# Key-sum for the linear-attention mix moved from per-tile TensorE products to a running GpSimd accumulator with one closing matmul

A Trainium2 kernel in raw Bass, reviewed for correctness before it was run.

## The reference

~~~python
import numpy as np
import jax
import jax.numpy as jnp
def _softmax(x, axis=-1):
    return jax.nn.softmax(x, axis=axis)
def _gelu(x):
    return jax.nn.gelu(x, approximate=True)
def _silu(x):
    return jax.nn.silu(x)
def _sigmoid(x):
    return jax.nn.sigmoid(x)
def _layernorm(x, axis=-1, eps=1e-05):
    m = jnp.mean(x, axis=axis, keepdims=True)
    v = jnp.var(x, axis=axis, keepdims=True)
    return (x - m) / jnp.sqrt(v + eps)
def _scatter_add(tgt, idx, src, axis=0):
    return tgt.at[idx].add(src)
def _segment_sum(src, seg, n):
    return jax.ops.segment_sum(src, seg, n)
kernel_name = 'mk_gps_d1_gnn_r32_d725ef'
def setup_inputs(seed: int=0):
    np.random.seed(seed)
    _w = jnp.asarray
    def _rec_inputs():
        import jax
        import jax.numpy as jnp
        _gk = jax.random.key(seed)
        x = 0.0001755 + 0.9998 * jax.random.normal(jax.random.fold_in(_gk, 1), (3125, 256), jnp.float32)
        src = jax.random.randint(jax.random.fold_in(_gk, 2), (50000,), 0, 3125, jnp.int32)
        dst = jnp.minimum((3125 * jax.random.uniform(jax.random.fold_in(_gk, 3), (50000,)) ** 2.0).astype(jnp.int32), 99999)
        _o = jnp.argsort(dst, stable=True)
        src = src[_o]
        dst = dst[_o]
        edge_attr_64 = jax.random.uniform(jax.random.fold_in(_gk, 11), (50000, 64), jnp.float32, 0.0, 1)
        return (x, src, dst, edge_attr_64)
    x, src, dst, edge_attr_64 = _rec_inputs()
    def _L0_gnn_setup():
        import jax, jax.numpy as jnp
        import numpy as np
        N, E, HID, NRBF = (10000, 10000, 256, 64)
        key = jax.random.key(seed)
        ks = jax.random.split(key, 12)
        def lin(k, fin, fout):
            bound = 1.0 / np.sqrt(fin)
            kw, kb = jax.random.split(k)
            W = jax.random.uniform(kw, (fin, fout), jnp.float32, -bound, bound)
            b = jax.random.uniform(kb, (fout,), jnp.float32, -bound, bound)
            return (W, b)
        W1, b1 = lin(ks[0], NRBF, HID)
        W2, b2 = lin(ks[1], HID, HID)
        U1, c1 = lin(ks[2], 2 * HID, HID)
        U2, c2 = lin(ks[3], HID, HID)
        h = jax.random.normal(ks[4], (N, HID), jnp.float32)
        edge_index = jax.random.randint(ks[5], (2, E), 0, N, jnp.int64)
        rbf = jax.random.uniform(ks[6], (E, NRBF), jnp.float32)
        return {'h': h, 'edge_index': edge_index, 'rbf': rbf, 'W1': W1, 'b1': b1, 'W2': W2, 'b2': b2, 'U1': U1, 'c1': c1, 'U2': U2, 'c2': c2}
    _L0_gnn_all = _L0_gnn_setup()
    _L0_gnn_in = {k: v for k, v in _L0_gnn_all.items() if k in ('W1', 'b1', 'W2', 'b2', 'U1', 'c1', 'U2', 'c2')}
    del _L0_gnn_all
    def _L0_mix_setup():
        import jax, jax.numpy as jnp
        import numpy as np
        import math
        EMBED = 256
        HEADS = 4
        HEAD_DIM = EMBED // HEADS
        OUT_DIM = 256
        LN_EPS = 1e-05
        def _qkv_init(key):
            spread = math.sqrt(3.0 / EMBED)
            gain, delta = (0.01, 0.01)
            w = jax.random.uniform(key, (EMBED, EMBED), minval=-spread, maxval=spread) * gain
            return w + delta * jnp.eye(EMBED, dtype=w.dtype)
        def _layer_norm(x, g, b):
            mu = jnp.mean(x, axis=-1, keepdims=True)
            var = jnp.mean(jnp.square(x - mu), axis=-1, keepdims=True)
            return (x - mu) * jax.lax.rsqrt(var + LN_EPS) * g + b
        def _split_heads(x, B, S):
            return x.reshape(B, S, HEADS, HEAD_DIM).transpose(0, 2, 1, 3)
        key = jax.random.key(seed)
        ks = jax.random.split(key, 6)
        seq = jax.random.normal(ks[0], (4, 256, EMBED), dtype=jnp.float32)
        wq = _qkv_init(ks[1])
        wk = _qkv_init(ks[2])
        wv = _qkv_init(ks[3])
        bound = 1.0 / math.sqrt(EMBED)
        wo = jax.random.uniform(ks[4], (OUT_DIM, EMBED), minval=-bound, maxval=bound)
        bo = jax.random.uniform(ks[5], (OUT_DIM,), minval=-bound, maxval=bound)
        ln_k_g = jnp.ones((HEAD_DIM,), jnp.float32)
        ln_k_b = jnp.zeros((HEAD_DIM,), jnp.float32)
        ln_v_g = jnp.ones((HEAD_DIM,), jnp.float32)
        ln_v_b = jnp.zeros((HEAD_DIM,), jnp.float32)
        return {'seq': seq, 'wq': wq, 'wk': wk, 'wv': wv, 'wo': wo, 'bo': bo, 'ln_k_g': ln_k_g, 'ln_k_b': ln_k_b, 'ln_v_g': ln_v_g, 'ln_v_b': ln_v_b}
    _L0_mix_all = _L0_mix_setup()
    _L0_mix_in = {k: v for k, v in _L0_mix_all.items() if k in ('wq', 'wk', 'wv', 'wo', 'bo', 'ln_k_g', 'ln_k_b', 'ln_v_g', 'ln_v_b')}
    del _L0_mix_all
    def _L0_ffn_setup():
        import jax, jax.numpy as jnp
        import numpy as np
        D_MODEL = 256
        N_EXPERTS = 16
        HIDDEN = 512
        SCALE = 0.02
        key = jax.random.key(seed)
        ks = jax.random.split(key, 5)
        x = jax.random.normal(ks[0], (4, 256, D_MODEL), dtype=jnp.float32)
        gate_w = jax.random.normal(ks[1], (D_MODEL, N_EXPERTS), dtype=jnp.float32) * SCALE
        gate_b = jnp.zeros((N_EXPERTS,), dtype=jnp.float32)
        w1 = jax.random.normal(ks[2], (N_EXPERTS, D_MODEL, HIDDEN), dtype=jnp.float32) * SCALE
        w2 = jax.random.normal(ks[3], (N_EXPERTS, D_MODEL, HIDDEN), dtype=jnp.float32) * SCALE
        w3 = jax.random.normal(ks[4], (N_EXPERTS, HIDDEN, D_MODEL), dtype=jnp.float32) * SCALE
        return {'x': x, 'gate_w': gate_w, 'gate_b': gate_b, 'w1': w1, 'w2': w2, 'w3': w3}
    _L0_ffn_all = _L0_ffn_setup()
    _L0_ffn_in = {k: v for k, v in _L0_ffn_all.items() if k in ('gate_w', 'gate_b', 'w1', 'w2', 'w3')}
    del _L0_ffn_all
    return {'x': x, 'src': src, 'dst': dst, 'edge_attr_64': edge_attr_64, 'L0_gnn_W1': _L0_gnn_in['W1'], 'L0_gnn_b1': _L0_gnn_in['b1'], 'L0_gnn_W2': _L0_gnn_in['W2'], 'L0_gnn_b2': _L0_gnn_in['b2'], 'L0_gnn_U1': _L0_gnn_in['U1'], 'L0_gnn_c1': _L0_gnn_in['c1'], 'L0_gnn_U2': _L0_gnn_in['U2'], 'L0_gnn_c2': _L0_gnn_in['c2'], 'L0_mix_wq': _L0_mix_in['wq'], 'L0_mix_wk': _L0_mix_in['wk'], 'L0_mix_wv': _L0_mix_in['wv'], 'L0_mix_wo': _L0_mix_in['wo'], 'L0_mix_bo': _L0_mix_in['bo'], 'L0_mix_ln_k_g': _L0_mix_in['ln_k_g'], 'L0_mix_ln_k_b': _L0_mix_in['ln_k_b'], 'L0_mix_ln_v_g': _L0_mix_in['ln_v_g'], 'L0_mix_ln_v_b': _L0_mix_in['ln_v_b'], 'L0_ffn_gate_w': _L0_ffn_in['gate_w'], 'L0_ffn_gate_b': _L0_ffn_in['gate_b'], 'L0_ffn_w1': _L0_ffn_in['w1'], 'L0_ffn_w2': _L0_ffn_in['w2'], 'L0_ffn_w3': _L0_ffn_in['w3']}
def reference(x, src, dst, edge_attr_64, L0_gnn_W1, L0_gnn_b1, L0_gnn_W2, L0_gnn_b2, L0_gnn_U1, L0_gnn_c1, L0_gnn_U2, L0_gnn_c2, L0_mix_wq, L0_mix_wk, L0_mix_wv, L0_mix_wo, L0_mix_bo, L0_mix_ln_k_g, L0_mix_ln_k_b, L0_mix_ln_v_g, L0_mix_ln_v_b, L0_ffn_gate_w, L0_ffn_gate_b, L0_ffn_w1, L0_ffn_w2, L0_ffn_w3):
    import jax
    import jax.numpy as jnp
    def _L0_gnn_ref(h, edge_index, rbf, W1, b1, W2, b2, U1, c1, U2, c2):
        import jax, jax.numpy as jnp
        import numpy as np
        N, E, HID, NRBF = (10000, 10000, 256, 64)
        src, dst = (edge_index[0], edge_index[1])
        gate = jax.nn.sigmoid(jax.nn.silu(rbf @ W1 + b1) @ W2 + b2)
        msg = gate * h[src]
        aggr = jax.ops.segment_sum(msg, dst, num_segments=h.shape[0])
        upd = jax.nn.silu(jnp.concatenate([h, aggr], axis=-1) @ U1 + c1) @ U2 + c2
        return h + upd
    def _L0_mix_ref(seq, wq, wk, wv, wo, bo, ln_k_g, ln_k_b, ln_v_g, ln_v_b):
        import jax, jax.numpy as jnp
        import numpy as np
        import math
        EMBED = 256
        HEADS = 4
        HEAD_DIM = EMBED // HEADS
        OUT_DIM = 256
        LN_EPS = 1e-05
        def _qkv_init(key):
            spread = math.sqrt(3.0 / EMBED)
            gain, delta = (0.01, 0.01)
            w = jax.random.uniform(key, (EMBED, EMBED), minval=-spread, maxval=spread) * gain
            return w + delta * jnp.eye(EMBED, dtype=w.dtype)
        def _layer_norm(x, g, b):
            mu = jnp.mean(x, axis=-1, keepdims=True)
            var = jnp.mean(jnp.square(x - mu), axis=-1, keepdims=True)
            return (x - mu) * jax.lax.rsqrt(var + LN_EPS) * g + b
        def _split_heads(x, B, S):
            return x.reshape(B, S, HEADS, HEAD_DIM).transpose(0, 2, 1, 3)
        B, S, _ = seq.shape
        q = _split_heads(seq @ wq.T, B, S)
        k = _split_heads(seq @ wk.T, B, S)
        v = _split_heads(seq @ wv.T, B, S)
        k = _layer_norm(k, ln_k_g, ln_k_b)
        v = _layer_norm(v, ln_v_g, ln_v_b)
        kv = jnp.einsum('bhsd,bhse->bhde', k, v) / S
        ga = jnp.einsum('bhsd,bhde->bhse', q, kv)
        ga = ga.transpose(0, 2, 1, 3).reshape(B, S, EMBED)
        return ga @ wo.T + bo
    def _L0_ffn_ref(x, gate_w, gate_b, w1, w2, w3):
        import jax, jax.numpy as jnp
        import numpy as np
        D_MODEL = 256
        N_EXPERTS = 16
        HIDDEN = 512
        SCALE = 0.02
        n_experts = w1.shape[0]
        logits = jnp.einsum('bsd,de->bse', x, gate_w) + gate_b
        probs = jax.nn.softmax(logits, axis=-1)
        top_probs, top_idx = jax.lax.top_k(probs, 2)
        top_probs = top_probs / jnp.sum(top_probs, axis=-1, keepdims=True)
        dispatch = jnp.sum(jax.nn.one_hot(top_idx, n_experts, dtype=x.dtype) * top_probs[..., None], axis=-2)
        h1 = jnp.einsum('bsd,edh->bseh', x, w1)
        h2 = jnp.einsum('bsd,edh->bseh', x, w2)
        hidden = jax.nn.silu(h1) * h2
        expert_out = jnp.einsum('bseh,eho->bseo', hidden, w3)
        return jnp.einsum('bseo,bse->bso', expert_out, dispatch)
    edge_index = jnp.stack([src, dst])
    xn = _layernorm(x, axis=-1)
    x = x + _L0_gnn_ref(xn, edge_index, edge_attr_64, L0_gnn_W1, L0_gnn_b1, L0_gnn_W2, L0_gnn_b2, L0_gnn_U1, L0_gnn_c1, L0_gnn_U2, L0_gnn_c2) + _L0_mix_ref(xn[None], L0_mix_wq, L0_mix_wk, L0_mix_wv, L0_mix_wo, L0_mix_bo, L0_mix_ln_k_g, L0_mix_ln_k_b, L0_mix_ln_v_g, L0_mix_ln_v_b)[0]
    x = x + _L0_ffn_ref(_layernorm(x, axis=-1)[None], L0_ffn_gate_w, L0_ffn_gate_b, L0_ffn_w1, L0_ffn_w2, L0_ffn_w3)[0]
    return x
_drawn_inputs = setup_inputs
def setup_inputs(seed=0):
    import zlib
    import numpy as np
    out = dict(_drawn_inputs(seed))
    spreads = {'L0_mix_ln_k_g': (1.0, 0.6),
     'L0_mix_ln_k_b': (0.0, 0.8),
     'L0_mix_ln_v_g': (1.0, 0.6),
     'L0_mix_ln_v_b': (0.0, 0.8),
     'L0_ffn_gate_b': (0.0, 0.8)}
    factors = {'edge_attr_64': 8.0,
     'L0_gnn_W1': 7.81,
     'L0_gnn_b1': 8.0,
     'L0_gnn_W2': 7.594,
     'L0_gnn_b2': 27.245,
     'L0_gnn_c1': 8.0,
     'L0_gnn_c2': 3.126,
     'L0_mix_wq': 8.0,
     'L0_mix_wk': 8.0,
     'L0_mix_wv': 8.0,
     'L0_mix_wo': 8.0,
     'L0_mix_bo': 3.091,
     'L0_ffn_gate_w': 7.388,
     'L0_ffn_w1': 6.792,
     'L0_ffn_w2': 6.72,
     'L0_ffn_w3': 6.709}
    for name, (base, spread) in spreads.items():
        noise = np.random.default_rng([zlib.crc32(name.encode()), seed]).standard_normal(out[name].shape)
        drawn = base * np.exp(spread * noise) if base else spread * noise
        out[name] = jnp.asarray(drawn.astype(out[name].dtype))
    for name, factor in factors.items():
        out[name] = (out[name] * factor).astype(out[name].dtype)
    return out
~~~

## The kernel before

This version passed the check below.

Parts that the change does not touch are left out, as marked.

~~~python
import concourse.bass as bass
import concourse.mybir as mybir
from contextlib import ExitStack
f32 = mybir.dt.float32
f32r = mybir.dt.float32r
bf16 = mybir.dt.bfloat16
i32 = mybir.dt.int32
ALU = mybir.AluOpType
ACT = mybir.ActivationFunctionType
X = mybir.AxisListType.X
P = 128
N, D, E, RB = 3125, 256, 50000, 64
DC = D // P
NT = -(-N // P)
NP = NT * P
LAST = N - (NT - 1) * P
EG = 512
ET = EG // P
NG = -(-E // EG)
EP = NG * EG
W = 96
FW = 2 * W
NW = -(-NP // FW)
AW = NW * FW
FAR = 1 << 20
HEADS, HD = 4, 64
NX, HF = 16, 512
HC = HF // P
SB = 256
CHUNKS = ((0, 6), (6, 12), (12, 16), (16, 20), (20, NT))
NB = -(-NT // 2)
XN2AT = {3: (0, 2), 4: (2, 4), 5: (4, 6), 6: (6, 8), 7: (8, 10), 8: (10, 12), 9: (12, 14), 10: (14, 18), 11: (18, 20)}
RCUT = (0, 6, 12, NT)
XN2B = 4
TCUT = (0, 6, 12, 18, NT)
NTC = len(TCUT) - 1
TAILB = (6, 7, 0, 1)
RBANK = (2, 3, 4)
XCUT = (0, 2, 4, 10, 16, NT - 1)
KLAG = 9
KVCUT = (0, 6, 12, 18, 22, NT)
XB = 4
HB = 4
CAPB = (2 * N - NX) // SB + NX
CAPB += CAPB % 2
LOWP = (2 * N - 1) // (2 * SB)
NS = CAPB * SB // P
PARTS = ((0, 0), (0, 1), (1, 0))
EPS = 1e-5
MAGIC = 1597463007.0
# ... lines 51 to 72 left out
def gps_layer(nc, x_d, src_d, dst_d, first_d, rbf_d, W1_d, b1_d, W2_d, b2_d, U1_d, c1_d, U2_d, c2_d,
              wq_d, wkvT_d, woT_d, bo_d, kg_d, kb_d, vg_d, vb_d, gw_d, gb_d, w1_d, w2_d, w3_d, out_d):
    xn_d = nc.dram_tensor("xn_rows", (NP, D), f32).ap()
    XW = D + 2
    xn2_d = nc.dram_tensor("xn2_rows", (NP, XW), f32).ap()
    ctx = ExitStack()
    with ctx:
        def sb(name, shape, dt=f32):
            return ctx.enter_context(nc.sbuf_tensor(name, shape, dt))
        def sem(name):
            return ctx.enter_context(nc.semaphore(name))
        ident = sb("ident", [P, P])
        ones = sb("ones", [P, P])
        before = sb("before", [P, P])
        iota = sb("iota", [P, FW])
# ... lines 88 to 117 left out
        M = wkv[:, :, 0:D]
# ... lines 119 to 129 left out
        EV = DC * AW
        th = [part(big, EV + ET * D * i, ET, D) for i in range(2)]
        hgx = sb("hgx", [P, 2 * ET * D])
        r_v, r_u, r_w = (part(hgx, 1536 + 64 * i, 48) for i in range(3))
        xn = [sb(f"xn{i}", [P, D])[:, :] for i in range(2)] + [part(hgx, 512 + D * i, D) for i in range(2)]
        hg = [part(big, EV + ET * D * (2 + i), ET, D) for i in range(2)] + \
             [part(hgx, ET * D * i, ET, D) for i in range(2)]
        msg = [part(big, EV + ET * D * (4 + i), ET, D) for i in range(2)]
        fr = sb("fr", [P, 12 * 1024], f32r)
# ... lines 139 to 141 left out
        W2s = [part(fr, 5632 + DC * D * k, DC, D) for k in range(2)]
        U1s = [part(fr, 6656 + 1024 * k, 2 * DC, D) for k in range(2)]
        UMs = [part(fr, 8704 + 1024 * k, 2 * DC, D) for k in range(2)]
        xns = [[part(fr, 512 * (2 * i + k), DC, 2 * P) for k in range(2)] for i in range(2)]
        ags = [[part(fr, 2048 + 512 * (2 * i + k), DC, 2 * P) for k in range(2)] for i in range(2)]
        sts = [[part(fr, (4096, 10752)[i] + 512 * k, DC, 2 * P) for k in range(2)] for i in range(2)]
        ws = [[part(fr, 1024 * (2 * r + k), 4, D) for k in range(2)] for r in range(3)]
        xTs = [[part(fr, 6144 + 512 * (2 * i + k), DC, SB) for k in range(2)] for i in range(2)]
        hids = [[part(fr, 8192 + HC * SB * (2 * i + k), HC, SB) for k in range(2)] for i in range(2)]
        srcs = sb("srcs", [P, NG * ET], i32)
        dstf = sb("dstf", [P, NG * ET])
        rel = sb("rel", [P, NG * ET])
        dsti = rel[:, :].bitcast(i32)
        basef = sb("basef", [P, NG])
        basei = sb("basei", [P, NG], i32)
        left_p = sb("left_p", [P, 1])
        flag = sb("flag", [P, 1], i32)
        rbf = [sb(f"rbf{i}", [P, EG]) for i in range(2)]
        cover = rbf[1][:, 0:NG * ET]
        below = rbf[0][:, 0:NG * ET]
        h1f = sb("h1f", [P, DC, EG])
        oh = [sb(f"oh{i}", [P, ET, FW]) for i in range(2)]
        idx = [sb(f"idx{i}", [P, ET], i32) for i in range(2)]
        sq = [h1f[:, i, :] for i in range(2)]
        oflat = [oh[i][:, :, :].rearrange("p s w -> p (s w)") for i in range(2)]
        xt2 = [oflat[i % 2][:, i // 2 * D:(i // 2 + 1) * D].rearrange("p (c q) -> p c q", c=DC) for i in range(4)]
        khs = [oflat[i][:, 0:2 * (P + 2)].rearrange("p (j c) -> p j c", j=2) for i in range(2)]
        vhs = [oflat[i][:, 2 * (P + 2):2 * (P + 2) + D] for i in range(2)]
        hflat = h1f[:, :, :].rearrange("p c e -> p (c e)")
        MX = EV + ET * D * 5
        kvt = part(big, MX, DC, P)
        kv_t = part(big, MX + 256, DC, P)
        kv_r = part(big, MX + 512, DC, P)
        A1 = part(big, MX + 512, DC, D)
        kv_s = v_b[:, 0:DC]
        sst = [part(hflat, 512 * i, DC, 2 * P) for i in range(2)]
        lg = part(big, EV, NT, NX)
        ohk = part(big, EV + 400, NT, 2, NX)
        t_b = part(big, EV + 1200, NT, 2, NX)
        me, cu = ([part(big, EV + 2000 + 448 * k + NX * (a + r), NX, b - a + 1)
                   for r, (a, b) in enumerate(zip(RCUT, RCUT[1:]))] for k in range(2))
        mask = [part(big, EV + 2896 + 112 * min(r, 1) * 1, NX, b - a + 1)
                for r, (a, b) in enumerate(((0, 6), (12, NT)))]
        t_a = part(big, EV + 3232, 8, NX)
        tcmp = part(big, EV + 3360, CAPB, NX)
        tops = part(big, EV + 4000, 2, NT)
        c_e = part(big, EV + 4064, NX)
        cend = part(big, EV + 4080, NX)
        off = part(big, EV + 4096, NX)
        texp_f = part(big, EV + 4112, CAPB)
        rank = part(big, EV + 4160, NT, 2).bitcast(i32)
        slo = part(big, EV + 4224, NT, 2).bitcast(i32)
        shi = part(big, EV + 4288, NT, 2).bitcast(i32)
        hsel = part(big, EV + 4352, NT, 2)
        hif = part(big, EV + 4416, NT, 2)
        nmr = part(big, EV + 4480, NT)
        marks = lambda mem, at, n: part(mem, at, n).bitcast(bf16)
# ... lines 199 to 206 left out
        lastp = sb("lastp", [P, 1], i32)
        wts = part(hgx, 64, NT, 2)
        exw = part(hgx, 128 + 3 * NS, NT)
        tab = part(hgx, 128, NS).bitcast(i32)
        dest = part(hgx, 128 + NS, NS).bitcast(i32)
        wslot = part(hgx, 128 + 2 * NS, NS)
        tf = [part(big, EV + 128 * i, NS) for i in range(2)]
        kth = part(big, EV + 256, NS, 2)
        w_own = part(hgx, 8, 2, 2)
        sloti = [part(big, EV + 448 + 96 * i, NS).bitcast(i32) for i in range(3)]
        upto = wq[:, 0, 0:P]
        wst = [[part(big, 1024 * (2 * r + i), 4, D) for i in range(2)] for r in range(3)]
        xfl = xnT[:, :, :].rearrange("p c n -> p (c n)")
        tA = [marks(xnT[:, k, :], 0, NT * P // 2).rearrange("p (t l) -> p t l", l=P) for k in range(2)]
        xs = [part(hgx, 512 + 2 * XW * i, 2, XW) for i in range(2)]
        gate = [part(xfl, 1024 + 512 * i, 512) for i in range(2)]
        hidf = [part(xfl, 2048 + 512 * i, 2, SB) for i in range(2)]
        ys = [part(xfl, 3072 + 512 * i, 2, D) for i in range(2)]
        ps = ctx.enter_context(nc.psum_tensor("ps", [P, 8, 512], f32))
        s_par = sem("params_in")
        s_wkv = sem("wkv_in")
        s_cen = sem("wkv_centred")
        s_x = [sem(f"x_in{i}") for i in range(len(XCUT))]
        s_cb = sem("node_biases_in")
        s_edge = sem("edge_tables_in")
        s_src = sem("src_in")
        s_const = sem("constants_made")
        s_pc = sem("pool_steps")
        s_xpad = sem("x_padding_zeroed")
        s_dve = sem("vector_steps")
        s_wsum = sem("wkv_heads_summed")
        s_left = sem("uncovered_marked")
        s_xn = sem("xn_made")
        s_xnst = [sem(f"xn_stored{i}") for i in range(XB)]
        s_tp = sem("xn_transposed")
        s_xt = sem("xt_copied")
        s_kv = sem("kv_projected")
        s_kvd = sem("kv_drained")
        s_sq = sem("squares_summed")
        s_kvr = sem("kv_rstd_made")
        s_kh = sem("k_scaled")
        s_vh = sem("v_scaled")
        s_khp = sem("kv_summed")
        s_mx = sem("mix_products")
        s_mv = sem("mix_vector")
        s_rbf = [sem(f"rbf_in{i}") for i in range(2)]
        s_whi = sem("edge_weights_high")
        s_wlow = sem("edge_weights_low")
        s_rhi = sem("rbf_high")
        s_rlo = sem("rbf_low")
        s_hhi = sem("edge_hidden_high")
        s_hlo = sem("edge_hidden_low")
        s_w1 = sem("edge_w1_done")
        s_silu = sem("edge_silu_done")
        s_w2 = sem("edge_w2_done")
        s_zb = sem("edge_bias_added")
        s_th = sem("edge_tanh_done")
        s_turn = sem("gather_turn")
        s_hg = [sem(f"src_rows_in{i}") for i in range(HB)]
        s_msg = sem("messages_made")
        s_sc = sem("messages_scattered")
        s_aggz = sem("aggregate_zeroed")
        s_agg = sem("window_added")
        s_cov = sem("uncovered_counted")
        s_flag = sem("flag_ready")
        s_gnn = sem("aggregate_done")
        s_xcb = sem("x_plus_biases")
        s_uhi = sem("update_weights_high")
        s_ulo = sem("update_weights_low")
        s_nhi = sem("node_operands_high")
        s_nlo = sem("node_operands_low")
        s_ux = sem("xn_parts_done")
# ... lines 279 to 328 left out
        NPAR = 21
        @block.sync
        def _(sp):
# ... lines 332 to 391 left out
            def load_w(i, p, first=False):
                e = sp.value_load(texp[0:1, ds(i, 1)], min_val=0, max_val=NX - 1)
                for r in range(3):
# ... lines 395 to 401 left out
                    else:
                        sp.dma_start(wst[r][p], w3_d[ds(e, 1), :, :].rearrange("e (c p) h -> p (e c) h", p=P))\
                            .then_inc(s_win[r][p], 16)
            load_w(0, 0, True)
            load_w(1, 1, True)
            sp.wait_ge(s_texp, 2)
            end = last_pair(sp, lastp)
# ... lines 409 to 412 left out
            for p in range(2):
                sp.wait_ge(s_yst[p], 32 * end + 32)
            sp.sem_inc(s_out, 1)
            sp.wait_ge(s_out, 1)
        @block.gpsimd
        def _(pool):
            made = [0]
            def link(ins):
                made[0] += 1
                ins.then_inc(s_pc, 1)
                pool.wait_ge(s_pc, made[0])
            pool.memset(x[:, NT - 1, :], 0.0).then_inc(s_xpad, 1)
            link(pool.memset(ident[:, :], 0.0))
            link(pool.affine_select(out=ident[:, :], in_=ident[:, :], compare_op=ALU.not_equal, fill=1.0,
                                    base=0, pattern=[[-1, P]], channel_multiplier=1))
            link(pool.memset(ones[:, :], 1.0))
            link(pool.affine_select(out=before[:, :], in_=ones[:, :], compare_op=ALU.is_gt, fill=0.0,
                                    base=0, pattern=[[1, P]], channel_multiplier=-1))
            link(pool.iota(iota[:, :], [[1, FW]], base=0, channel_multiplier=0,
                           allow_small_or_imprecise_dtypes=True))
            link(pool.iota(tile_of[:, :, :], [[1, NT], [0, 2]], base=0, channel_multiplier=0,
                           allow_small_or_imprecise_dtypes=True))
            link(pool.iota(row_of[:, :], [[1, 2]], base=1, channel_multiplier=2,
                           allow_small_or_imprecise_dtypes=True))
            link(pool.affine_select(out=valid[:, :], in_=ones[:, 0:1], compare_op=ALU.is_gt, fill=0.0,
                                    base=LAST, pattern=[[0, 1]], channel_multiplier=-1))
            for p in range(2):
                link(pool.memset(khs[p][:, :, P:P + 2], 1.0))
            link(pool.iota(spare[:, :], [[0, CAPB], [P, SB // P]], base=NP, channel_multiplier=1,
                           allow_small_or_imprecise_dtypes=True))
            pool.sem_inc(s_const, 1)
            def low(halves, of):
                return pool.tensor_tensor(halves[1], of, halves[0].bitcast(f32), ALU.subtract)
            def add_biases(t):
                pool.wait_ge(s_xn, t + 1)
                pool.tensor_tensor(x[:, t, :], x[:, t, :], cb[:, 0, :], ALU.add).then_inc(s_xcb, 1)
            def scale_v(t):
                pool.wait_ge(s_kvr, t + 1)
                pool.wait_ge(s_khp, t + 1)
                pool.tensor_tensor(vhs[t % 2].rearrange("p (h d) -> p h d", d=HD),
                                   kvc[:, t, D:2 * D].rearrange("p (h d) -> p h d", d=HD),
                                   kvr[:, t * 8 + 4:t * 8 + 8].unsqueeze(2).to_broadcast([P, 4, HD]), ALU.mult)\
                    .then_inc(s_vh, 1)
            def centre_wkv():
                pool.wait_ge(s_wsum, 1)
                heads = wkv[:, :, :].rearrange("p c (h d) -> p (c h) d", d=HD)
                link(pool.tensor_scalar(v_p[:, :], v_p[:, :], 1.0 / HD, None, ALU.mult))
                pool.tensor_tensor(heads, heads, v_p[:, :].unsqueeze(2).to_broadcast([P, DC * 8, HD]), ALU.subtract)\
                    .then_inc(s_cen, 1)
            def edge_tables():
                pool.wait_ge(s_edge, 32)
                g = lambda ap: ap.rearrange("p (g s) -> p g s", s=ET)
                pool.tensor_copy(dstf[:, :], dsti)
                link(pool.tensor_copy(basef[:, :], basei[:, :]))
                link(pool.tensor_scalar(basef[:, :], basef[:, :], 0.0, float(AW - W), ALU.max, ALU.min))
                pool.tensor_copy(basei[:, :], basef[:, :])
                link(pool.tensor_tensor(g(rel[:, :]), g(dstf[:, :]),
                                        basef[:, :].unsqueeze(2).to_broadcast([P, NG, ET]), ALU.subtract))
                pool.tensor_scalar(cover, rel[:, :], 0.0, None, ALU.is_ge)
                link(pool.tensor_scalar(below, rel[:, :], float(W), None, ALU.is_lt))
                link(pool.tensor_tensor(cover, cover, below, ALU.mult))
            def edges_left():
                link(pool.tensor_scalar(dstf[:, :], dstf[:, :], 1.0, None, ALU.add))
                link(pool.tensor_tensor(cover, dstf[:, :], cover, ALU.mult))
                link(pool.tensor_tensor(dstf[:, :], dstf[:, :], cover, ALU.subtract))
                link(pool.tensor_scalar(dstf[:, :], dstf[:, :], -1.0, None, ALU.add))
                pool.tensor_scalar(cover, dstf[:, :], 0.0, None, ALU.is_ge)
                link(pool.tensor_scalar(below, dstf[:, :], float(N), None, ALU.is_lt))
                pool.tensor_tensor(cover, cover, below, ALU.mult).then_inc(s_left, 1)
            centre_wkv()
            pool.wait_ge(s_cb, 32)
            link(pool.tensor_tensor(cb[:, 0, :], cb[:, 0, :], cb[:, 1, :], ALU.add))
            edge_tables()
            edges_left()
            for t in range(NT):
                scale_v(t)
                add_biases(t)
            for p in range(XB):
                pool.wait_ge(s_xnst[p], 16 * ((NT + XB - 1 - p) // XB))
            pool.wait_ge(s_src, 16)
            def edges(n0):
                for i in range(NG):
                    pool.wait_ge(s_msg, n0 + max(i + 1, HB))
                    if type(n0) is not int:
                        pool.sem_inc(s_turn, 1)
                    for s in range(ET):
                        col = i * ET + s
                        pool.indirect_dma_start(hg[i % HB][:, s, :], None, xn_d[:, :],
                                                bass.IndirectOffsetOnAxis(srcs[:, col:col + 1], 0))\
                            .then_inc(s_hg[i % HB], 16)
            pool.wait_ge(s_kh, NT)
            pool.wait_ge(s_flag, 1)
            left = pool.value_load(flag[0:1, 0:1], min_val=0, max_val=E)
            edges(0)
            with pool.If(left > 0):
                with pool.Fori(0, NW) as w:
                    edges((w + 1) * NG)
            def node_low(v, q, n=2):
                for k, (halves, src) in enumerate(((xns[q], xnT), (ags[q], agg))):
                    pool.wait_ge(s_nhi, v * 2 + k + 1)
                    last = low([h[:, :, 0:n * P] for h in halves], src[:, :, ds(v * 2 * P, n * P)])
                last.then_inc(s_nlo, 1)
            def silu_low(v, q, n=2):
                pool.wait_ge(s_shi, v + 1)
                low([h[:, :, 0:n * P] for h in sts[q]], sst[q][:, :, 0:n * P]).then_inc(s_slo, 1)
# ... lines 518 to 587 left out
        def _(act):
# ... lines 589 to 603 left out
            def clear(u):
                a, b = u * 2 * D, min((u + 1) * 2 * D, EV)
                if a >= EV:
                    return
                act.wait_ge(s_kh, u + 1)
                act.wait_ge(s_vh, u + 1)
                last = act.copy(big[:, a:b], before[:, 0:1].to_broadcast([P, b - a]))
# ... lines 611 to 744 left out
            act.activation(exw[:, :], exw[:, :], ACT.Exp).then_inc(s_ex, 1)
            act.activation(hgx[:, 0:1], before[:, 0:1], ACT.Silu)
            for c in range(NTC):
                act.wait_ge(s_eq, c + 1)
# ... lines 749 to 785 left out
            def block_steps(i, j, p, jn, last=False):
# ... lines 787 to 802 left out
                if not last:
                    w_high(1, i + 1, jn, 1 - p)
            w_high(0, 0, 0, 0, True)
            slots_high(0, 0)
            w_high(1, 0, 0, 0, True)
            block_steps(0, 0, 0, 0)
            block_steps(1, 0, 1, 1)
# ... lines 810 to 817 left out
            block_steps(end * 2, end, 0, end)
            block_steps(end * 2 + 1, end, 1, end + 1, last=True)
            copy_y(end * 2 + 1, end, 1)
        @block.vector
        def _(dve):
# ... lines 823 to 844 left out
                if t >= nb:
                    dve.wait_ge(stored[t % nb], t // nb * 16)
                    dve.wait_ge(used, t - nb + 3)
                dve.tensor_scalar(xn[t % nb], x[:, t, :], mv[:, t, 0:1], rstd[:, t:t + 1],
                                  ALU.subtract, ALU.mult).then_inc(ready, 1)
            def sum_sq(t, p):
                dve.wait_ge(s_kvd, t + 3)
                dve.tensor_reduce(ssq[:, t * 8:t * 8 + 8], sq[p].rearrange("p (h d) -> p h d", d=HD), X, ALU.add)\
                    .then_inc(s_sq, 1)
            def kv_batch(k):
                a, b = KVCUT[k], KVCUT[k + 1]
                return a, b, kvr[:, a * 8:b * 8], r_v[:, 0:(b - a) * 8], r_u[:, 0:(b - a) * 8], r_w[:, 0:(b - a) * 8]
            def kv_seed(k):
                a, b, y, v, u, w = kv_batch(k)
                dve.wait_ge(s_sq, b + 2)
                link(dve.tensor_scalar(v, ssq[:, a * 8:b * 8], EPS, None, ALU.add))
                link(dve.tensor_scalar(u.bitcast(i32), v.bitcast(i32), 1, None, ALU.arith_shift_right))
                link(dve.tensor_scalar(y.bitcast(i32), u.bitcast(i32), -1.0, MAGIC, ALU.mult, ALU.add))
            def kv_step(k, i):
                a, b, y, v, u, w = kv_batch(k)
                link(dve.tensor_tensor(u, y, y, ALU.mult))
                link(dve.scalar_tensor_tensor(w, u, -0.5, v, ALU.mult, ALU.mult))
                link(dve.scalar_tensor_tensor(y, w, 1.5, y, ALU.add, ALU.mult))
                if i == 2:
                    dve.sem_inc(s_kvr, b - a)
            def scale_k(t, p):
                dve.wait_ge(s_kvr, t + 1)
                dve.wait_ge(s_khp, t + 1)
                dve.tensor_tensor(khs[p][:, :, 0:P].rearrange("p j (h d) -> p j h d", d=HD),
                                  kvc[:, t, 0:D].rearrange("p (j h d) -> p j h d", j=2, d=HD),
                                  kvr[:, t * 8:t * 8 + 4].rearrange("p (j h) -> p j h", j=2).unsqueeze(3)
                                  .to_broadcast([P, 2, 2, HD]), ALU.mult).then_inc(s_kh, 1)
            def rbf_low(n0, i, p):
                dve.wait_ge(s_rhi, n0 + i + 1)
                q = slice(RB, P)
                dve.tensor_tensor(rbs[p][q, :], rbf[p][q, :], rbs[p][q, :].bitcast(f32), ALU.subtract)\
                    .then_inc(s_rlo, 1)
            def h1_low(n0, i, p):
                dve.wait_ge(s_hhi, n0 + i + 1)
                dve.tensor_tensor(h1s[p][1], h1f[:, :, :], h1s[p][0].bitcast(f32), ALU.subtract).then_inc(s_hlo, 1)
            dve.sem_inc(s_sq, 2)
            dve.sem_inc(s_rlo, 2)
            dve.sem_inc(s_hlo, 1)
            dve.sem_inc(s_zb, 4)
            dve.sem_inc(s_msg, HB)
            dve.sem_inc(s_agg, 2)
            dve.wait_ge(s_const, 1)
            def get_x(t):
                if t in XCUT:
                    dve.wait_ge(s_x[XCUT.index(t)], 16)
                return stats(t)
            for t in range(4):
                last = get_x(t)
            dve.wait_ge(s_wkv, 16)
            dve.tensor_reduce(v_p[:, :], wkv[:, :, :].rearrange("p c (h d) -> p (c h) d", d=HD), X, ALU.add)\
                .then_inc(s_wsum, 1)
            link(last)
# ... lines 902 to 950 left out
            def mix_kv():
                dve.wait_ge(s_kh, NT)
                dve.wait_ge(s_vh, NT)
                link(dve.memset(kvt, 0.0))
                dve.wait_ge(s_mx, 1)
                both = lambda ap: ap.unsqueeze(1).to_broadcast([P, DC, P])
                dve.tensor_copy(kv_s, ps[:, 4:6, P:P + 1].rearrange("p c n -> p (c n)"))
# ... lines 958 to 970 left out
            def mix_a1():
                dve.wait_ge(s_mx, 2)
                link(dve.tensor_copy(A1, ps[:, 4, :].rearrange("p (c n) -> p c n", c=DC)))
                dve.sem_inc(s_mv, 1)
            def mix_m():
                dve.wait_ge(s_mx, 3)
                link(dve.tensor_scalar(M, ps[:, 5, :].rearrange("p (c n) -> p c n", c=DC), 1.0 / N, None, ALU.mult))
                for c in range(DC):
# ... lines 979 to 1171 left out
            link(dve.tensor_copy(c_e, c_i[:, :]))
            link(dve.tensor_tensor_scan(cend, ones[:, 0:NX], c_e, 0.0, ALU.mult, ALU.add))
            link(dve.tensor_tensor(off, cend, c_e, ALU.subtract))
            def experts(a, b):
# ... lines 1176 to 1277 left out
            block_steps(end * 2, 0)
            block_steps(end * 2 + 1, 1, last=True)
        @block.tensor
        def _(pe):
            mm = pe.matmul
            pe.sem_inc(s_uo, 2)
            pe.sem_inc(s_ux, 2)
            pe.wait_ge(s_const, 1)
            pe.sem_inc(s_tp, 2)
            pe.sem_inc(s_kv, 2)
            def transpose_xn(t, p, bank, ready, made, copied=None, buf=None):
                pe.wait_ge(made, t + 1)
                if copied is not None:
                    pe.wait_ge(*copied)
                of = xn[p if buf is None else buf]
                for c in range(DC):
                    last = pe.transpose(ps[:, bank + p, c * P:(c + 1) * P], of[:, c * P:(c + 1) * P], ident[:, :])
                last.then_inc(ready, 1)
            def project(t):
                pe.wait_ge(s_xt, t + 1)
                pe.wait_ge(s_kvd, t + 1)
                for c in range(DC):
                    last = mm(ps[:, 2 + t % 2, :], xnT[:, c, t * P:(t + 1) * P], wkv[:, c, :],
                              start=c == 0, stop=c == DC - 1)
                last.then_inc(s_kv, 1)
            pe.sem_inc(s_khp, 2)
            def sum_kv(t, p, start=False, stop=False):
                pe.wait_ge(s_kh, t + 1)
                pe.wait_ge(s_vh, t + 1)
                for c in range(DC):
                    mm(ps[:, 4 + c, 0:P + 1], vhs[p][:, c * P:(c + 1) * P], khs[p][:, c, 0:P + 1], start=start, stop=stop)
                mm(ps[:, 6, 0:D].rearrange("p (c d) -> p c d", c=DC), ones[:, :], khs[p][:, :, 0:P],
                   start=start, stop=stop).then_inc(s_khp, 1)
            transpose_xn(0, 0, 0, s_tp, s_xn)
            transpose_xn(1, 1, 0, s_tp, s_xn)
            pe.wait_ge(s_cen, 1)
            def next_xn(t):
                if t < NT:
                    transpose_xn(t, t % 2, 0, s_tp, s_xn, (s_xt, t - 1), t % XB)
            pe.sem_inc(s_w1, 4)
            pe.sem_inc(s_w2, 4)
            pe.sem_inc(s_sc, 2)
            def up(n0, i, p):
                pe.wait_ge(s_rlo, n0 + i + 3)
                pe.wait_ge(s_silu, (n0 + i) * 2 + 4)
                for m in range(DC):
                    for k in range(2):
                        last = mm(ps[:, m, :], W1s[k][:, m * P:(m + 1) * P], rbs[p], start=k == 0, stop=k == 1)
                    last.then_inc(s_w1, 1)
            for t in range(NT):
                if t > 0:
                    next_xn(t + 2)
                project(t)
                if t == 0:
                    next_xn(2)
                if t >= KLAG:
                    sum_kv(t - KLAG, (t - KLAG) % 2, start=t == KLAG)
                if t == 16:
                    pe.wait_ge(s_cov, 1)
                    mm(ps[:, 7, 0:1], ones[:, :], left_p[:, :], start=True, stop=True).then_inc(s_cov, 1)
            for t in range(NT - KLAG, NT):
                sum_kv(t, t % 2, stop=t == NT - 1)
                if t == NT - 3:
                    pe.wait_ge(s_wlow, 1)
                    up(0, 0, 0)
            pe.wait_ge(s_khp, NT + 2)
            pe.sem_inc(s_mx, 1)
            def mix_a1():
                pe.wait_ge(s_mv, 1)
                for c in range(DC):
                    last = mm(ps[:, 4, c * D:(c + 1) * D], kvt[:, c, :], woT[:, c, :], start=True, stop=True)
                last.then_inc(s_mx, 1)
                pe.wait_ge(s_flag, 1)
            def mix_m():
                pe.wait_ge(s_mv, 2)
                for m in range(DC):
                    for c in range(DC):
                        last = mm(ps[:, 5, m * D:(m + 1) * D], wq[:, c, m * P:(m + 1) * P], A1[:, c, :],
                                  start=c == 0, stop=c == DC - 1)
                last.then_inc(s_mx, 1)
            def edges(n0, h0, w_n, mix=(nothing, nothing)):
                def gates(i, p):
                    pe.wait_ge(s_hlo, n0 + i + 2)
                    for s in range(ET):
                        if s % 2 == 0:
                            pe.wait_ge(s_zb, (n0 + i) * 2 + s // 2 + 1)
                        for c in range(DC):
                            for a, b in PARTS:
                                last = mm(ps[:, 2 + 4 * p + s // 2, (s % 2) * D:(s % 2 + 1) * D],
                                          h1s[p][a][:, c, s * P:(s + 1) * P], W2s[b][:, c, :],
                                          start=c == 0 and (a, b) == PARTS[0], stop=c == DC - 1 and (a, b) == PARTS[-1])
                        if s % 2:
                            last.then_inc(s_w2, 1)
                def scatter(i, p):
                    pe.wait_ge(s_msg, n0 + i + HB + 1)
                    pe.wait_ge(s_agg, n0 + i + 1)
                    for c in range(DC):
                        for s in range(ET):
                            last = mm(ps[:, 4 + p, c * w_n:(c + 1) * w_n], msg[p][:, s, c * P:(c + 1) * P],
                                      oh[p][:, s, 0:w_n], start=s == 0, stop=s == ET - 1)
                    last.then_inc(s_sc, 1)
# ... lines 1379 to 1408 left out
            def node_u1(v, q, first=False):
# ... lines 1410 to 1412 left out
                for m in range(DC):
                    for k in range(2 * DC):
                        if first and m == 0 and k == DC:
                            pe.wait_ge(s_nlo, v + 1)
                        for a, b in PARTS:
                            last = mm(ps[:, q, m * 2 * P:(m + 1) * 2 * P], U1s[a][:, k, m * P:(m + 1) * P],
                                      (xns if k < DC else ags)[q][b][:, k % DC, :],
                                      start=k == 0 and (a, b) == PARTS[0], stop=k == 2 * DC - 1 and (a, b) == PARTS[-1])
                last.then_inc(s_u1, 1)
            def node_m(v, q, n=2):
# ... lines 1423 to 1425 left out
                for h in range(n):
                    for k in range(DC):
                        for a, b in PARTS:
                            last = mm(ps[:, 2 + 2 * q + h, 0:D], xns[q][a][:, k, h * P:(h + 1) * P],
                                      UMs[b][:, DC + k, :], start=k == 0 and (a, b) == PARTS[0], stop=False)
                last.then_inc(s_ux, 1)
# ... lines 1432 to 1434 left out
            def node_silu(v, q, n=2):
                pe.wait_ge(s_slo, v + 3)
                for h in range(n):
                    for k in range(DC):
                        for a, b in PARTS:
                            last = mm(ps[:, 2 + 2 * q + h, 0:D], sts[q][a][:, k, h * P:(h + 1) * P],
                                      UMs[b][:, k, :], start=False, stop=k == DC - 1 and (a, b) == PARTS[-1])
                return last
# ... lines 1443 to 1446 left out
            def gate_logits(t, i, bank):
                pe.wait_ge(s_xt2, t + 1)
                for c in range(DC):
                    last = mm(ps[:, bank, D:D + NX], xt2[i][:, c, :], gw[:, c, :], start=c == 0, stop=c == DC - 1)
                last.then_inc(s_lg, 1)
            def count(r):
                n = RCUT[r + 1] - RCUT[r]
                pe.wait_ge(s_m12, r + 1)
                to = ps[:, RBANK[r], D:D + NX * n].rearrange("p (e t) -> p e t", e=NX)
                mm(to, upto, me[r][:, :, 1:], start=True, stop=False)
                return mm(to, ones[:, :], cu[r][:, :, 1:], start=False, stop=True)
            pe.wait_ge(s_nxl, 1)
            node_m(0, 0)
            node_u1(0, 0, first=True)
            for v in range(NB):
                tiles = range(*XN2AT.get(v - 1, (0, 0)))
# ... lines 1463 to 1480 left out
            def keep_clock(n):
                for _ in range(n):
                    mm(ps[:, 5, :], U1s[0][:, 0, 0:P], U1s[0][:, 0:DC, :].rearrange("p k d -> p (k d)"),
                       start=True, stop=True)
            count(1).then_inc(s_cnt, 1)
            pe.wait_ge(s_x1, NB + 1)
# ... lines 1487 to 1496 left out
            count(2)
            mm(ps[:, RBANK[2], D + 13 * NX:D + 14 * NX], ones[:, :], cu[2][:, :, 13], start=True, stop=True)\
                .then_inc(s_cnt, 1)
            keep_clock(18)
            def place(c):
# ... lines 1502 to 1506 left out
                for t in range(a, b):
                    for k in range(2):
                        last = mm(ps[:, 2, 0:2 * NS], tA[k][:, t, :],
                                  tB[c][:, 2 * (t - a) + k, :, :].rearrange("p v w -> p (v w)"),
                                  start=t == 0 and k == 0, stop=t == NT - 1 and k == 1)
# ... lines 1512 to 1527 left out
            def expert_up(i, p, q):
# ... lines 1529 to 1531 left out
                for m in range(2):
                    for k in range(2):
                        for c in range(DC):
                            for a, b in PARTS:
                                last = mm(ps[:, 2 * m + q, k * SB:(k + 1) * SB],
                                          ws[q][a][:, 2 * m + c, k * P:(k + 1) * P], xTs[p][b][:, c, :],
                                          start=c == 0 and (a, b) == PARTS[0], stop=c == DC - 1 and (a, b) == PARTS[-1])
                    last.then_inc(s_h, 1)
            def expert_down(i, p, r=2):
# ... lines 1541 to 1543 left out
                for s in range(2):
                    for k in range(HC):
                        for a, b in PARTS:
                            last = mm(ps[:, 4 + p, s * D:(s + 1) * D], hids[p][a][:, k, s * P:(s + 1) * P],
                                      ws[r][b][:, k, :],
                                      start=k == 0 and (a, b) == PARTS[0], stop=k == HC - 1 and (a, b) == PARTS[-1])
# ... lines 1550 to 1570 left out
def kernel(x, src, dst, edge_attr_64, L0_gnn_W1, L0_gnn_b1, L0_gnn_W2, L0_gnn_b2, L0_gnn_U1, L0_gnn_c1,
# ... lines 1572 to 1581 left out
    arrays = {
# ... lines 1583 to 1586 left out
        "rbf": np.tile(rbf.reshape(NG, EG, RB).transpose(0, 2, 1), (1, P // RB, 1)),
# ... lines 1588 to 1597 left out
    args = [nc.dram_tensor(k, v.shape, mybir.dt.from_np(v.dtype), kind="ExternalInput").ap()
            for k, v in arrays.items()]
    out = nc.dram_tensor("out", (N, D), f32, kind="ExternalOutput").ap()
# ... lines 1601 to 1604 left out
~~~

## The change

The column sum of the scaled keys was built by a `ones` matmul over `khs` for every node tile. The new version lets GpSimd add each tile of `khs` into an SBUF accumulator `ksum` and reduces over partitions once, with a single `ones` matmul into bank 6 after the last tile. This removes a net 24 fp32 matmuls from TensorE. A new semaphore `s_ks` orders the adds, the reuse of `khs` and the closing product.

~~~diff
--- before.py
+++ after.py
@@ -166,8 +166,9 @@
         oflat = [oh[i][:, :, :].rearrange("p s w -> p (s w)") for i in range(2)]
         xt2 = [oflat[i % 2][:, i // 2 * D:(i // 2 + 1) * D].rearrange("p (c q) -> p c q", c=DC) for i in range(4)]
         khs = [oflat[i][:, 0:2 * (P + 2)].rearrange("p (j c) -> p j c", j=2) for i in range(2)]
         vhs = [oflat[i][:, 2 * (P + 2):2 * (P + 2) + D] for i in range(2)]
+        ksum = part(hgx, 1024, 2, P)
         hflat = h1f[:, :, :].rearrange("p c e -> p (c e)")
         MX = EV + ET * D * 5
         kvt = part(big, MX, DC, P)
         kv_t = part(big, MX + 256, DC, P)
@@ -246,8 +247,9 @@
         s_kvr = sem("kv_rstd_made")
         s_kh = sem("k_scaled")
         s_vh = sem("v_scaled")
         s_khp = sem("kv_summed")
+        s_ks = sem("k_added")
         s_mx = sem("mix_products")
         s_mv = sem("mix_vector")
         s_rbf = [sem(f"rbf_in{i}") for i in range(2)]
         s_whi = sem("edge_weights_high")
@@ -437,8 +439,9 @@
             link(pool.affine_select(out=valid[:, :], in_=ones[:, 0:1], compare_op=ALU.is_gt, fill=0.0,
                                     base=LAST, pattern=[[0, 1]], channel_multiplier=-1))
             for p in range(2):
                 link(pool.memset(khs[p][:, :, P:P + 2], 1.0))
+            link(pool.memset(ksum, 0.0))
             link(pool.iota(spare[:, :], [[0, CAPB], [P, SB // P]], base=NP, channel_multiplier=1,
                            allow_small_or_imprecise_dtypes=True))
             pool.sem_inc(s_const, 1)
             def low(halves, of):
@@ -452,8 +455,12 @@
                 pool.tensor_tensor(vhs[t % 2].rearrange("p (h d) -> p h d", d=HD),
                                    kvc[:, t, D:2 * D].rearrange("p (h d) -> p h d", d=HD),
                                    kvr[:, t * 8 + 4:t * 8 + 8].unsqueeze(2).to_broadcast([P, 4, HD]), ALU.mult)\
                     .then_inc(s_vh, 1)
+            def add_k(t):
+                pool.wait_ge(s_kh, t + 1)
+                pool.wait_ge(s_ks, t + 2)
+                pool.tensor_tensor(ksum, ksum, khs[t % 2][:, :, 0:P], ALU.add).then_inc(s_ks, 1)
             def centre_wkv():
                 pool.wait_ge(s_wsum, 1)
                 heads = wkv[:, :, :].rearrange("p c (h d) -> p (c h) d", d=HD)
                 link(pool.tensor_scalar(v_p[:, :], v_p[:, :], 1.0 / HD, None, ALU.mult))
@@ -483,10 +490,12 @@
             pool.wait_ge(s_cb, 32)
             link(pool.tensor_tensor(cb[:, 0, :], cb[:, 0, :], cb[:, 1, :], ALU.add))
             edge_tables()
             edges_left()
+            pool.sem_inc(s_ks, 2)
             for t in range(NT):
                 scale_v(t)
+                add_k(t)
                 add_biases(t)
             for p in range(XB):
                 pool.wait_ge(s_xnst[p], 16 * ((NT + XB - 1 - p) // XB))
             pool.wait_ge(s_src, 16)
@@ -869,8 +878,9 @@
                     dve.sem_inc(s_kvr, b - a)
             def scale_k(t, p):
                 dve.wait_ge(s_kvr, t + 1)
                 dve.wait_ge(s_khp, t + 1)
+                dve.wait_ge(s_ks, t + 1)
                 dve.tensor_tensor(khs[p][:, :, 0:P].rearrange("p j (h d) -> p j h d", d=HD),
                                   kvc[:, t, 0:D].rearrange("p (j h d) -> p j h d", j=2, d=HD),
                                   kvr[:, t * 8:t * 8 + 4].rearrange("p (j h) -> p j h", j=2).unsqueeze(3)
                                   .to_broadcast([P, 2, 2, HD]), ALU.mult).then_inc(s_kh, 1)
@@ -1304,11 +1314,11 @@
             def sum_kv(t, p, start=False, stop=False):
                 pe.wait_ge(s_kh, t + 1)
                 pe.wait_ge(s_vh, t + 1)
                 for c in range(DC):
-                    mm(ps[:, 4 + c, 0:P + 1], vhs[p][:, c * P:(c + 1) * P], khs[p][:, c, 0:P + 1], start=start, stop=stop)
-                mm(ps[:, 6, 0:D].rearrange("p (c d) -> p c d", c=DC), ones[:, :], khs[p][:, :, 0:P],
-                   start=start, stop=stop).then_inc(s_khp, 1)
+                    last = mm(ps[:, 4 + c, 0:P + 1], vhs[p][:, c * P:(c + 1) * P], khs[p][:, c, 0:P + 1],
+                              start=start, stop=stop)
+                last.then_inc(s_khp, 1)
             transpose_xn(0, 0, 0, s_tp, s_xn)
             transpose_xn(1, 1, 0, s_tp, s_xn)
             pe.wait_ge(s_cen, 1)
             def next_xn(t):
@@ -1339,10 +1349,10 @@
                 sum_kv(t, t % 2, stop=t == NT - 1)
                 if t == NT - 3:
                     pe.wait_ge(s_wlow, 1)
                     up(0, 0, 0)
-            pe.wait_ge(s_khp, NT + 2)
-            pe.sem_inc(s_mx, 1)
+            pe.wait_ge(s_ks, NT + 2)
+            mm(ps[:, 6, 0:D], ones[:, :], ksum.rearrange("p c d -> p (c d)"), start=True, stop=True).then_inc(s_mx, 1)
             def mix_a1():
                 pe.wait_ge(s_mv, 1)
                 for c in range(DC):
                     last = mm(ps[:, 4, c * D:(c + 1) * D], kvt[:, c, :], woT[:, c, :], start=True, stop=True)
~~~

## The check

The check is the build for the chip, then a run in the instruction-level simulator with its race detector on. The run must end, and the outputs must be finite and agree with the reference within bounds. The ways it can end:

A. it passes
B. a data race: two accesses to the same memory (SBUF, PSUM or DRAM) that nothing orders, a PSUM bank conflict among them
C. a semaphore race: a wait that different increments can meet, or an increment or clear that is not ordered with a wait and can change what the wait sees
D. deadlock or hang: instructions wait on each other for ever, whether the build finds the cycle, the simulator stops, or the run times out
E. NaN or inf turns up in an output or on the way
F. wrong values: finite, but they differ from the reference by more than the check allows
G. a read of memory that was never written or still holds another tile's data, or an access out of bounds
H. the build refuses the kernel: no space, an operand or instruction that the hardware rules do not allow, or a check of the builder such as low-precision accumulation
I. the chip stops the program with an error

## The review, before the run

**Where `ksum` lives (least trusted).** `ksum = part(hgx, 1024, 2, P)` covers columns 1024..1279 of `hgx`. The other tenants of `hgx` are:
- `xn[2]` and `xn[3]` at 512..1023.
- `r_v`, `r_u` and `r_w` from 1536 to 1711.
- `hg[2]` at 0..1023 and `hg[3]` at 1024..2047, through `part(hgx, ET * D * i, ET, D)`.

So `ksum` is exactly `hg[3][:, 0, :]`, the destination of the 13th gather (i = 3, s = 0).

**What holds that gather back.** Pool runs `edges(0)` after waiting for `s_xnst`, `s_src`, `s_kh >= NT` and `s_flag >= 1`. For i = 0..3 the wait in `edges` is `max(i + 1, HB)` = 4. DVE supplies that at the start with `dve.sem_inc(s_msg, HB)`, so group 3 needs no earlier message.

`s_kh >= 25` only says that the last keys are scaled. The closing reader of `ksum` is `mm(ps[:, 6, 0:D], ones[:, :], ksum...)`, which runs after PE waits `s_ks >= 27` and signals `s_mx`. Pool never waits for `s_mx`.

The remaining candidate is `s_flag`. Its input is the count matmul at t == 16, well before `ksum` is finished. The code that sets the flag is not shown. It would order the gather if its engine had first made a wait that covers the closing product, such as `s_mx >= 1`. Issuing the count mid-loop suggests that the flag is meant to be early, so that gathers start at once.

Without such a wait, the PE read of `ksum` and the gather's write are unordered. Twelve earlier gathers give slack in time, but that is not ordering.

**Pool's own last add.** `add_k(24)` raises `s_ks` to 27, and no Pool instruction waits for 27. The Trainium skill's GPSIMD page says that completion gates only what waits on the instruction's semaphore. The add's write and the gather's write to the same bytes therefore lack an explicit edge too. The old tenants were covered: the `r_*` scratch by `s_kvr`, and the `xn` rows by `s_xnst` and the chain behind `s_kh`.

**Counts.**
- `s_ks` starts at 2 and reaches t + 3 after `add_k(t)`. The wait `t + 2` chains the adds. Safe.
- `scale_k(t)` waits `s_ks >= t + 1`, which is `add_k(t-2)` done, the previous reader of `khs[t % 2]`. Safe.
- `s_khp` still rises once per tile, now on the c = 1 matmul. `scale_k` and `scale_v` still see `sum_kv(t-2)`. Safe.
- PE waits `NT + 2` = 27 = 2 + 25. `s_mx` is now attached to the matmul, a true completion. Later values 2 and 3 are unchanged.

**Deadlock.** `add_k(t)` makes Pool wait for `scale_k(t)`. That needs `sum_kv(t-2)` and `add_k(t-2)`, and both rest on earlier tiles. ACT's `clear(u)` and PE's `sum_kv` already waited for both `s_kh` and `s_vh`, so no new cycle appears. The opening `pool.sem_inc(s_ks, 2)` follows table work that depends only on loads and `s_wsum`.

**PSUM.** Bank 6 takes one `start=True, stop=True` product of 256 columns. DVE reads it after `s_mx`. The sums in banks 4 and 5 precede it in PE order. Safe.

**Layout, dtype, initial value.** `ksum` is contiguous, so `"p c d -> p (c d)"` gives the old column order. All operands are fp32. The linked `memset` runs before `s_const`, and no early tenant uses 1024..1279.

**Numerics.** Adding 25 tiles per partition and then reducing 128 partitions is the same sum in another order. Padded rows give zero keys.

**Reuse of `oh`.** One-hots overwrite `khs` and `vhs`. If DVE writes them after `mix_kv`, its wait on `s_mx` now covers Pool's adds as well.

Chances: A 0.20, B 0.71, C 0.02, D 0.02, E 0.01, F 0.02, G 0.01, H 0.01, I 0.00.

Forecast: B

## The result

The version failed with a data race.

~~~text
RaceCondition: Single-core race (core 0)
WRITE(hgx) without proper synchronization with prior op READ(hgx) which is PE instruction #156, but this WRITE is only synchronized with PE instructions through #147. The current op is SDMA packets on SWDGE queue 0 (qPoolDynamic) engines 0,1,2,3,4,5,6,7,8,9,10,11,12,13,14,15 (#12 on engine 0).
Prior Instruction I-11168 :  PE Matmult wait:S[k_added]>=27 out=[dt.float32@ps_set+3072:[[4096, 128], [1, 256]]] in=[dt.float32@hgx_set+1024:[[2048, 128], [1, 256]], dt.float32@ones_set:[[128, 128], [1, 128]]] start_tensor_calc=True stop_tensor_calc=True tile_size=(128, 128) tile_position=(0, 0)  update:S[mix_products]++1
Current Instruction I-743 :  PL DMACopy out=[dt.float32@hgx_set+1024:[[2048, 128], [1, 256]]] in=[dt.float32@xn_rows_set:[[256, 3200], [1, 256]], dt.int32@srcs_set+12:[[392, 128], [1, 1]], R[Pool_last_index_741]] queue=qPoolDynamic mode=Copy oob_is_err=True cce_op=AluOpType.bypass single_packet=False ant_dge_precooked=False  update:S[src_rows_in3]+=16
~~~

## The repair

A later version passed the same check. Against the failing version:

~~~diff
--- before.py
+++ after.py
@@ -498,18 +498,20 @@
                 add_biases(t)
             for p in range(XB):
                 pool.wait_ge(s_xnst[p], 16 * ((NT + XB - 1 - p) // XB))
             pool.wait_ge(s_src, 16)
             def edges(n0):
                 for i in range(NG):
                     pool.wait_ge(s_msg, n0 + max(i + 1, HB))
                     if type(n0) is not int:
                         pool.sem_inc(s_turn, 1)
+                    elif i == 3:
+                        pool.wait_ge(s_mx, 1)
                     for s in range(ET):
                         col = i * ET + s
                         pool.indirect_dma_start(hg[i % HB][:, s, :], None, xn_d[:, :],
                                                 bass.IndirectOffsetOnAxis(srcs[:, col:col + 1], 0))\
                             .then_inc(s_hg[i % HB], 16)
             pool.wait_ge(s_kh, NT)
             pool.wait_ge(s_flag, 1)
             left = pool.value_load(flag[0:1, 0:1], min_val=0, max_val=E)
             edges(0)
~~~

## Why

**The shared bytes.** The change adds `ksum = part(hgx, 1024, 2, P)`, which is columns 1024 to 1279 of `hgx`. The gather buffers `[part(hgx, ET * D * i, ET, D) for i in range(2)]` are `hg[2]` and `hg[3]`, and ET * D is 1024. So `hg[3][:, 0, :]` is the same 256 columns.

The tool names exactly this pair. The prior read is `hgx_set+1024` into `ps_set+3072`. Column 3072 is 6 × 512, bank 6, so this is the closing `ones` matmul. The current write is a gather to `hgx_set+1024` with index column `srcs_set+12`. Since `col = i * ET + s`, 12 means i = 3, s = 0, and it signals `src_rows_in3`.

**What Pool had waited for.** In `edges(0)`, group 3 waits `s_msg >= max(4, HB)` = 4. `dve.sem_inc(s_msg, HB)` supplies that at the start, so the wait orders nothing against PE's read. Before it stand `s_xnst`, `s_src`, `s_kh >= NT` and `s_flag >= 1`.

The message's two numbers show how far those waits reach. Count PE's matmuls and transposes up to the closing product:
- 50 transposes, 50 products in `project` and 50 in `sum_kv`, two per tile for 25 tiles;
- 1 count matmul at t == 16;
- 4 in `up(0, 0, 0)`;
- the closing product.

That makes 156, the tool's number for the read. Counting back, 155 and 154 are `sum_kv(24)`, 153 and 152 are `sum_kv(23)`, and 151 to 148 are `up`. So 147 is the last matmul of `sum_kv(22)`.

That matmul takes `s_khp` to 2 + 23 = 25. `scale_k(24)` waits for `s_khp >= 25` and then makes `s_kh` 25, and Pool's `scale_v(24)` waits for the same value. So the waits on keys and values carry Pool to #147. `s_flag` carries it no further along PE. The closing matmul is nine instructions beyond.

The match assumes that the tool numbers only matmuls and transposes, from 1. The exact agreement of both numbers supports this.

**What changed the ordering.** Before the change, the `ones` product read `khs`, which lies in `oh`, not in `hgx`. The gather at i = 3 did not touch any operand of the key sum. Moving the accumulator into `hgx` put a late PE read on bytes that Pool refills without waiting for that read.

**The repair.** The lines are `elif i == 3:` and `pool.wait_ge(s_mx, 1)`. The closing matmul itself carries `.then_inc(s_mx, 1)`, so the value 1 means that its read of `ksum` is complete. The wait stands before all four gathers of group 3. Groups 0 and 1 go to `big` and group 2 goes to `hgx` 0 to 1023, so they need no delay.

The branch runs only where `n0` is an int, which is `edges(0)`. Later groups and the `Fori` passes follow it in Pool's stream, so once is enough.

The wait also covers Pool's own last add. PE's product waits for `s_ks >= NT + 2` = 27, so `s_mx >= 1` implies that `add_k(24)` has finished. It closes no cycle: `add_k(24)` comes before `edges(0)` in Pool's code, and the repaired version passed. It is a real edge between reader and writer, so it cures the fault rather than silencing the check. The repair has no other lines.

**Not settled.** The output shows one report. Whether the checker would also have objected to `add_k(24)` against the gather, without the wait, is not run. The code that sets `flag` is not shown; only its effect on the bound is visible.

## On a chip

It could do harm: the Trainium skill's architecture page calls unsynchronised concurrent access to the same memory a real hazard, and gathered node rows landing early would enter the key sum, giving finite but wrong mix results. From the code, PE's `up(0, 0, 0)` with its own waits and two `sum_kv` calls stand between the covered point and the read, while twelve gathers stand before the write; no run shows which comes first on a chip.

## The review in hindsight

The review was right, down to the pair of accesses. The deciding step was listing the early tenants of `hgx` and finding that `ksum` "is exactly `hg[3][:, 0, :]`". The list was not complete: `xs`, at columns 512 to 1543, also covers those columns, and the code that uses it is not shown. It then saw that group 3's `s_msg` wait is met by the opening `dve.sem_inc(s_msg, HB)`.

One step stayed softer than the code allowed. The review said that `s_kh >= 25` "only says that the last keys are scaled". `scale_k(24)` waits for `s_khp >= 25`, so that wait also proves `sum_kv(22)` complete on PE. Following it would have given the point that the key and value waits cover, the one the tool printed as #147. The doubt over `s_flag` was fairly stated, since the code that sets it is left out.

## What to carry to other kernels

When a new long-lived value is placed in a shared scratch buffer, list every other view of those columns and find the wait that holds the next writer until the last reader has finished. A ring's first trip deserves its own look: a wait that the opening fill already meets does not hold the writer back for a reader. Here the safe edge was a wait on the semaphore that the last reading instruction itself raises, placed just before the first overlapping write.
